# A change to a kernel

A Trainium2 kernel in raw Bass. Each change is traced through the code before it is run; then its result is given, and at the end why.

## The inputs

From the reference program:

~~~python
kernel_name = 'mk_perceiver_d1_seqx_r8_d3f6a2'
~~~

The reference program's inputs, by name, type and shape:

~~~text
x: float32 [1, 128, 512]
ctx_4096: float32 [1, 2048, 512]
mask_BxSxS2_ff0: float32 [1, 128, 2048]
L0_xattn_wq: float32 [512, 4096]
L0_xattn_wk: float32 [512, 1024]
L0_xattn_wv: float32 [512, 1024]
L0_xattn_wo: float32 [4096, 512]
L0_attn_in_proj_w: float32 [18560, 512]
L0_attn_conv_w: float32 [10240, 1, 4]
L0_attn_conv_b: float32 [10240]
L0_attn_dt_bias: float32 [128]
L0_attn_A_log: float32 [128]
L0_attn_D: float32 [128]
L0_attn_norm_weight: float32 [8192]
L0_attn_out_proj_w: float32 [512, 8192]
L0_ffn_weight_quantized: int32 [131072]
L0_ffn_weight_scales: float32 [512, 32]
L0_ffn_weight_zero_points: int32 [512, 32]
L0_ffn_bias: float32 [512]
~~~

## The kernel

This version passes the check below. Parts that the changes do not touch are left out, as marked.

~~~python
from contextlib import ExitStack
import numpy as np
import concourse.bass as bass
from concourse import mybir
F32 = mybir.dt.float32
F32R = mybir.dt.float32r
I32 = mybir.dt.int32
ALU = mybir.AluOpType
ACT = mybir.ActivationFunctionType
X_AXIS = mybir.AxisListType.X
P = 128
DM = 512
KC = DM // P
SK = 2048
KB = SK // 512
KT = SK // P
G = 8
HG = 4
DH = 128
# ... lines 20 to 30 left out
PAIRS = (slice(0, KC // 2), slice(KC // 2, KC))
# ... lines 32 to 37 stand in the diff
    if not isinstance(count, int) or count > 0:
# ... lines 39 to 41 left out
def build(nc, x, mask, ctx_t, rope_k_cos, rope_k_sin, rope_q_cos, rope_q_sin, wk, wv, wq, wo, w_dt, w_bc,
          w_hs, w_gate, w_out, conv_w, conv_b, dt_bias, a_log, d_skip, norm_w, q_packed, q_scale, q_zero,
          q_bias, out):
    with ExitStack() as whole:
        def sb(name, shape, dt=F32, scope=whole):
            return scope.enter_context(nc.sbuf_tensor(name, shape, dt))
# ... lines 48 to 55 left out
        ident = sb("ident", [P, P])
        ones = sb("ones", [P, P])
        upper = sb("upper", [P, P])
        ones_r = sb("ones_r", [P, P], F32R)
# ... lines 60 to 64 left out
        attn = ExitStack()
        ctx_hi = sb("ctx_hi", [P, KC, SK], F32R, attn)
# ... lines 67 to 72 stand in the diff
        sin_k = sb("sin_k", [P, SK], F32, attn)
        mask_sb = sb("mask_sb", [P, SK], F32, attn)
        pt_hi_01 = sb("pt_hi_01", [P, 2, 512], F32R, attn)
        pt_lo_01 = sb("pt_lo_01", [P, 2, 512], F32R, attn)
        third = ExitStack()
        sb("rope_a_first", [P, 512], F32, third)
        pt_hi_2 = sb("pt_hi_2", [P, 512], F32R, third)
# ... lines 80 to 102 stand in the diff
        cos_q = sb("cos_q", [P, DH // 2], F32, attn)
        sin_q = sb("sin_q", [P, DH // 2], F32, attn)
        block_max = sb("block_max", [P, HG, KB], F32, attn)
        neg_max = sb("neg_max", [P, HG], F32, attn)
        row_sum = sb("row_sum", [P, HG], F32, attn)
        inv_hi = sb("inv_hi", [P, HG], F32R, attn)
# ... lines 109 to 114 stand in the diff
        attn_lo = sb("attn_lo", [P, HG, P], F32R, output)
# ... lines 116 to 122 stand in the diff
        mam = ExitStack()
        arriving = ExitStack()
# ... lines 125 to 173 left out
        bank = [whole.enter_context(nc.psum_tensor(f"bank{i}", [P, 512], F32)) for i in range(8)]
        ring_a = bank[0:4]
        ring_b = bank[4:6]
        pv_bank, oq_bank = bank[6], bank[7]
        inv_sum, inv_lo = oq_bank[:, 0:HG], oq_bank[:, HG:2 * HG]
        dt_bank = bank[1]
# ... lines 180 to 197 stand in the diff
            bc_act_ready aT_mm step_decay_ready decay_rows_stored decay_in0 decay_in1 same_step_ready scan_ready g_mm gm_ready
# ... lines 199 to 203 left out
        s = {n: whole.enter_context(nc.semaphore(n)) for n in names}
# ... lines 205 to 210 stand in the diff
        @block.sync
        def _(sp):
            sp.dma_start(xres[:, :], x).then_inc(s["x_in"], 16)
            sp.dma_start(wk_raw[:, :, :], wk[0]).then_inc(s["wk_in"], 16)
            def load_context(b):
                sp.dma_start(ctx_raw[:, b, :, :], ctx_t[:, :, b * 512:(b + 1) * 512]).then_inc(ctx_in[b], 16)
            def load_rope_k(b):
                blk = slice(b * 512, (b + 1) * 512)
                sp.dma_start(cos_k[:, blk], rope_k_cos[:, blk]).then_inc(rope_k_in[b], 16)
# ... lines 220 to 260 stand in the diff
            sp.dma_start(w_dt_sb[:, :, :], w_dt).then_inc(s["dt_in"], 16)
# ... lines 262 to 307 left out
        def _(pe):
            def pairs(dst, left_hi, left_lo, right_hi, right_lo, first, last):
                pe.matmul(dst, left_hi, right_hi, start=first, stop=False)
                pe.matmul(dst, left_hi, right_lo, start=False, stop=False)
                return pe.matmul(dst, left_lo, right_hi, start=False, stop=last)
# ... lines 313 to 317 left out
            def first_head(g):
                return isinstance(g, int) and g == 0
            def project_k_block(g, b):
                if b == 0:
                    pe.wait_ge(s["wk_lo_ready"], g + 1)
                if not first_head(g):
                    pe.wait_ge(s["scores_masked"], HG * KB * g - KB + b + 1)
                for c in range(KC):
                    if first_head(g):
                        pe.wait_ge(s["ctx_lo_ready"], 2 * b + c // 2 + 1 if b < 2 else b + 3)
                    last = pairs(ring_a[b][:, :], wk_hi[:, c, :], wk_lo[:, c, :],
                                 ctx_hi[:, c, b * 512:(b + 1) * 512], ctx_lo[:, c, b * 512:(b + 1) * 512],
                                 c == 0, c == KC - 1)
                last.then_inc(s["kproj_ready"], 1)
# ... lines 332 to 400 stand in the diff
                    pe.wait_ge(s["last_exp"], t // 4 + 1)
# ... lines 402 to 404 left out
                last.then_inc(s["pT_mm"], 1)
            def attend(g, last_head):
                for t in range(KT + 2):
# ... lines 408 to 426 stand in the diff
                        last = pairs(pv_bank[:, :], v_hi[:, j, :], v_lo[:, j, :], pt_hi[j % 3], pt_lo[j % 3],
                                     j == 0, j == KT - 1)
                last.then_inc(s["pv_ready"], 1)
            def project_out(g):
                pe.wait_ge(s["wo_lo_ready"], g + 1)
                pe.wait_ge(s["attn_lo_ready"], g + 1)
                for h in range(HG):
                    last = pairs(oq_bank[:, :], attn_hi[:, h, :], attn_lo[:, h, :], wqo_hi[:, h, :], wqo_lo[:, h, :],
                                 h == 0, h == HG - 1)
# ... lines 436 to 464 stand in the diff
                for h in range(HG):
                    pe.wait_ge(s["attn_lo_ready"], G + h // 2)
# ... lines 467 to 590 left out
        def _(act):
# ... lines 592 to 600 stand in the diff
                    .then_inc(s["attn_hi_ready"], 1)
            def q_high(g):
                act.wait_ge(s["qT_mm"], g + 1)
                act.activation(qT_hi[:, :, :].rearrange("p h t -> p (h t)"), ring_b[0][:, :], ACT.Copy)\
# ... lines 605 to 642 stand in the diff
                        continue
                    act.activation(probs[:, h, :], probs[:, h, :], ACT.Exp, bias=neg_max[:, h:h + 1],
# ... lines 645 to 652 stand in the diff
                    act.activation(pt_hi[t % 3], ring_b[(t + 1) % 2][:, :], ACT.Copy).then_inc(s["pt_hi_ready"], 1)
# ... lines 654 to 661 stand in the diff
            act.wait_ge(first_ctx_in[0], 16)
            ctx_high(0, PAIRS[0])
            act.wait_ge(s["xnT_mm"], 1)
            act.activation(qx_hi[:, :, :].rearrange("p c t -> p (c t)"), oq_bank[:, :], ACT.Copy)\
# ... lines 666 to 699 stand in the diff
                act.wait_ge(s["attn_out_ready"], G + i)
                act.activation(attn_hi[:, 2 * i:2 * i + 2, :].rearrange("p h t -> p (h t)"),
                               probs[:, 1, 256 * i:256 * (i + 1)], ACT.Copy).then_inc(s["attn_hi_ready"], 1)
# ... lines 703 to 803 left out
        def _(dve):
            def half_stats(n, half):
                if n > 1:
                    dve.wait_ge(s["xres_half_added"], 2 * (n - 2) + half + 1)
                dve.bn_stats(stats[:, half, :], xres[:, HALVES[half]]).then_inc(s["norm_stats"], 1)
            def layer_norm(n):
                dve.wait_ge(s["norm_stats"], 2 * n)
                dve.bn_aggr(mean_var[:, :], stats[:, :, :].rearrange("p a b -> p (a b)")).then_inc(s["norm_agg"], 1)
# ... lines 812 to 870 stand in the diff
                        keep_wait_apart(dve)
                        dve.tensor_tensor_reduce(
                            out=probs[:, h, b * 512:(b + 1) * 512], in0=ring_a[b][:, :],
                            in1=mask_sb[:, b * 512:(b + 1) * 512], scale=1.0, scalar=LOWEST, op0=ALU.add, op1=ALU.max,
# ... lines 875 to 883 stand in the diff
                    dve.wait_ge(s["last_exp"], KB)
                    dve.tensor_reduce(row_sum[:, HG - 1:HG], block_max[:, HG - 1, :], X_AXIS, ALU.add)\
# ... lines 886 to 889 left out
                dve.tensor_scalar(inv_hi[:, :], inv_sum, 1.0, None, ALU.mult).then_inc(s["inv_hi_ready"], 1)
# ... lines 891 to 898 stand in the diff
                dve.wait_ge(s["pT_mm"], KT * g + 1)
                dve.tensor_tensor(diag_lo, ident[:, :].unsqueeze(1).broadcast_to([P, HG, P]),
                                  inv_lo.unsqueeze(2).broadcast_to([P, HG, P]), ALU.mult)\
                    .then_inc(s["diag_ready"], 1)
            def pt_low(g, last_head):
                for t in range(KT):
                    dve.wait_ge(s["pt_hi_ready"], KT * g + t + 1)
                    dve.tensor_tensor(pt_lo[t % 3], ring_b[(t + 1) % 2][:, :], pt_hi[t % 3].bitcast(F32), ALU.subtract)\
                        .then_inc(s["pt_lo_ready"], 1)
                    if t == sum_steps(last_head)[0]:
# ... lines 909 to 914 stand in the diff
                dve.tensor_tensor(probs[:, 1, 0:512], pv_bank[:, :], probs[:, 2, 0:512], ALU.mult)\
                    .then_inc(s["attn_out_ready"], 1)
            def add_out(g):
                dve.wait_ge(s["oproj_ready"], g + 1)
# ... lines 919 to 929 left out
            def ctx_low(b, i, pieces=slice(0, KC)):
                dve.wait_ge(s["ctx_hi_ready"], i)
                dve.tensor_tensor(ctx_lo[:, pieces, b * 512:(b + 1) * 512], ctx_raw[:, b, pieces, :],
                                  ctx_hi[:, pieces, b * 512:(b + 1) * 512].bitcast(F32), ALU.subtract)\
                    .then_inc(s["ctx_lo_ready"], 1)
            def first_k_rotate(b):
                dve.wait_ge(rope_k_in[b], 32)
                k_rotate(0, b)
            ctx_low(0, 1, PAIRS[0])
            dve.wait_ge(s["qx_hi_ready"], 1)
            dve.tensor_tensor(qx_lo[:, :, :].rearrange("p c t -> p (c t)"), oq_bank[:, :],
# ... lines 941 to 974 stand in the diff
            for i in range(2):
                two = slice(256 * i, 256 * (i + 1))
                dve.tensor_tensor(probs[:, 1, two], pv_bank[:, two], probs[:, 2, two], ALU.mult)\
                    .then_inc(s["attn_out_ready"], 1)
            for i in range(2):
                two = slice(2 * i, 2 * i + 2)
# ... lines 981 to 1050 left out
            def scan_decay(n, i):
                dve.wait_ge(decay_in[i], 16 * n + 16)
                for j in range(2):
                    heads = decay[:, i, 4 * j:4 * j + 4, :].rearrange("p h l -> p (h l)")
                    dve.tensor_tensor_scan(heads, heads, same_step_bank[:, :], 0.0, ALU.mult, ALU.max)\
                        .then_inc(s["scan_ready"], 1)
            def decay_products(n, i):
                for j in range(2):
                    heads = decay[:, i, 4 * j:4 * j + 4, :].rearrange("p h l -> p (h l)")
# ... lines 1060 to 1070 left out
            def scale_weights():
                dve.wait_ge(s["digits_off"], KC)
                for o in range(KC):
                    last = dve.tensor_tensor(weights[:, o, :].rearrange("p (g k) -> p g k", g=QG),
# ... lines 1075 to 1162 left out
        def _(pool):
# ... lines 1164 to 1168 left out
            def split_weight(raw, hi, lo, arrived, hi_done, lo_done, g):
                pool.wait_ge(arrived, 16 * (g + 1))
                keep_wait_apart(pool)
                pool.tensor_copy(hi[:, :, :], raw[:, :, :]).then_inc(hi_done, 1)
# ... lines 1173 to 1189 stand in the diff
                    .then_inc(done, 1)
            pool.memset(half_neg[:, :], -0.5).then_inc(s["consts_ready"], 1)
            pool.memset(ones[:, :], 1.0).then_inc(s["consts_ready"], 1)
            pool.wait_ge(s["consts_ready"], 2)
            pool.tensor_copy(ones_r[:, :], ones[:, :]).then_inc(s["ones_r_ready"], 1)
            pool.affine_select(out=ident[:, :], in_=ones[:, :], compare_op=ALU.is_equal, fill=0.0, base=0,
                               pattern=[[-1, P]], channel_multiplier=1).then_inc(s["consts_ready"], 1)
            pool.affine_select(out=upper[:, :], in_=ones[:, :], compare_op=ALU.is_ge, fill=0.0, base=0,
# ... lines 1198 to 1212 stand in the diff
                pool.tensor_tensor(w_out_lo[:, i, :, :], w_out_sb[:, i, :, :], w_out_hi[:, i, :, :].bitcast(F32),
                                   ALU.subtract).then_inc(s["wout_lo_ready"], 1)
# ... lines 1215 to 1247 left out
def _rope_tables():
    freq = _F(1.0) / _F(10000.0) ** (np.arange(0, DH, 2, dtype=_F) / _F(DH))
    angle = np.arange(SK, dtype=_F)[:, None] * freq[None, :].astype(_F)
    cos, sin = np.cos(angle.astype(np.float64)), np.sin(angle.astype(np.float64))
# ... lines 1252 to 1298 left out
~~~

## The check

Each version is built for the chip and then run in the instruction-level simulator with its race detector on. The run must end, and the outputs must be finite and agree with the reference within bounds. A version can fail by a data race, a semaphore race, a deadlock, NaN or inf, wrong values, a read of memory that it has not written, or a refusal by the build. The simulator fills memory that was never written with NaN and refuses most reads of bytes that still belong to an earlier tile. The race detector takes semaphore waits and drains, with what follows from them, as order. Queue order serves between TensorE's matmuls and transposes, except in the row-tile case below; on another engine it does not order a compute instruction's write after an earlier compute instruction's read, whatever the distance. It also counts as data races, when nothing orders them, two engines on one PSUM bank and 32-partition quadrant, reads included; two matmuls from different row tiles of one tiling mode into one bank and quadrant; and two Pool instructions in which different Q7 cores both read or both write the same 16 partitions, the cores being counted from each operand's start partition. A wait on an engine's compute instruction covers its earlier compute instructions. Most reads of SBUF or PSUM bytes last written under another tensor's name are refused, padding included.

## Change 1, to the kernel above

~~~diff
--- before.py
+++ after.py
@@ -32,6 +32,9 @@
 HALVES = (slice(0, DM // 2), slice(DM // 2, DM))
 EPS = 1e-5
 LOWEST = -3.4028234663852886e38
+ROPE_STEPS = (3, 5, 7, 9)
+def rope_slot(b):
+    return 1 if b == 0 else 0
 def sum_steps(last_head):
     return (11, 12, 14, 15) if last_head else (1, 4, 7, 8)
 def at_least(eng, sem, count):
@@ -67,6 +70,13 @@
         ctx_lo = sb("ctx_lo", [P, KC, SK], F32R, attn)
         k_hi = sb("k_hi", [P, SK], F32R, attn)
         k_lo = sb("k_lo", [P, SK], F32R, attn)
+        first_half = ExitStack()
+        wva_hi = sb("wva_hi", [P, KC, HG * DH], F32R, first_half)
+        arriving = ExitStack()
+        wva_raw = sb("wva_raw", [P, KC, HG * DH], F32, arriving)
+        arriving.close()
+        wva_lo = sb("wva_lo", [P, KC, HG * DH], F32R, first_half)
+        first_half.close()
         v_hi = sb("v_hi", [P, KT, DH], F32R, attn)
         v_lo = sb("v_lo", [P, KT, DH], F32R, attn)
         cos_k = sb("cos_k", [P, SK], F32, attn)
@@ -80,23 +90,17 @@
         sb("rope_b_first", [P, 512], F32, third)
         pt_lo_2 = sb("pt_lo_2", [P, 512], F32R, third)
         third.close()
-        diagonal = ExitStack()
-        diag_hi = sb("diag_hi", [P, HG, P], F32R, diagonal)
-        diagonal.close()
         rope_a = sb("rope_a", [P, 2, 512], F32, attn)
         rope_b = sb("rope_b", [P, 2, 512], F32, attn)
         pt_hi = [pt_hi_01[:, 0, :], pt_hi_01[:, 1, :], pt_hi_2[:, :]]
         pt_lo = [pt_lo_01[:, 0, :], pt_lo_01[:, 1, :], pt_lo_2[:, :]]
         wqo_hi = sb("wqo_hi", [P, KC, 512], F32R, attn)
         wk_hi = sb("wk_hi", [P, KC, DH], F32R, attn)
-        wv_hi = sb("wv_hi", [P, KC, DH], F32R, attn)
         arriving = ExitStack()
         wk_raw = sb("wk_raw", [P, KC, DH], F32, arriving)
-        wv_raw = sb("wv_raw", [P, KC, DH], F32, arriving)
         wqo_raw = sb("wqo_raw", [P, KC, 512], F32, arriving)
         arriving.close()
         wk_lo = sb("wk_lo", [P, KC, DH], F32R, attn)
-        wv_lo = sb("wv_lo", [P, KC, DH], F32R, attn)
         wqo_lo = sb("wqo_lo", [P, KC, 512], F32R, attn)
         qT_hi = sb("qT_hi", [P, HG, P], F32R, attn)
         qT_lo = sb("qT_lo", [P, HG, P], F32R, attn)
@@ -109,6 +113,13 @@
         stage = ExitStack()
         ctx_raw = sb("ctx_raw", [P, KB, KC, 512], F32, stage)
         stage.close()
+        second_half = ExitStack()
+        wvb_hi = sb("wvb_hi", [P, KC, HG * DH], F32R, second_half)
+        arriving = ExitStack()
+        wvb_raw = sb("wvb_raw", [P, KC, HG * DH], F32, arriving)
+        arriving.close()
+        wvb_lo = sb("wvb_lo", [P, KC, HG * DH], F32R, second_half)
+        second_half.close()
         output = ExitStack()
         sb("probs_of_three", [P, HG - 1, SK], F32, output)
         attn_hi = sb("attn_hi", [P, HG, P], F32R, output)
@@ -116,7 +127,7 @@
         output.close()
         turned = ExitStack()
         probs_r = sb("probs_r", [P, HG, SK], F32R, turned)
-        diag_lo = probs_r[:, :, 0:P]
+        diag_lo, diag_hi = probs_r[:, :, 0:P], probs_r[:, :, P:2 * P]
         turned.close()
         probs = sb("probs", [P, HG, SK], F32, attn)
         attn.close()
@@ -180,18 +191,20 @@
         bc_bank = [bank[0], bank[2], bank[3], bank[4]]
         last_step_bank = bank[1][:, MH:MH + P]
         same_step_bank = bank[7]
+        v_bank = [bank[5], bank[6]]
+        v_store = [nc.dram_tensor(f"v_{part}", (G // HG, KT, P, HG * DH), F32).ap() for part in ("high", "low")]
         decay_rows = nc.dram_tensor("decay_rows", (CH, HC * P), F32).ap()
         gm_bank = [bank[1], bank[5]]
         def ygT_bank(t, last_chunk):
             return bank[3] if last_chunk and t >= 2 else bank[4]
         def hs_bank(n, i):
             return bank[6] if isinstance(n, int) and n == 0 and i == 1 else bank[0]
-        names = """consts_ready ones_r_ready x_in mask_in tables_in bias_in wk_in wv_in
+        names = """consts_ready ones_r_ready x_in mask_in tables_in bias_in wk_in wva_in wvb_in v_in v_out0 v_out1
             wq_in wo_in out_stored xres_half_added norm_stats norm_agg norm_eps norm_rstd xn_ready xnT_mm xnT_ready
-            qx_hi_ready qx_lo_ready first_wq_hi first_wq_lo wq_hi_ready wq_lo_ready wo_hi_ready wo_lo_ready
-            attn_hi_ready attn_lo_ready ctx_hi_ready ctx_lo_ready wk_hi_ready wk_lo_ready wv_hi_ready wv_lo_ready
+            qx_hi_ready qx_lo_ready krope_sin qrope_sin wq_hi_ready wq_lo_ready wo_hi_ready wo_lo_ready
+            attn_hi_ready attn_lo_ready ctx_hi_ready ctx_lo_ready wk_hi_ready wk_lo_ready wva_hi_ready wva_lo_ready wvb_hi_ready wvb_lo_ready
             kproj_ready krope_mul krope_add k_hi_ready k_lo_ready qproj_ready qrope_mul qrope_add qT_mm qT_hi_ready
-            qT_lo_ready vproj_ready v_copied vT_mm v_hi_ready v_lo_ready scores_ready scores_masked neg_max_ready
+            qT_lo_ready v_mm v_hi_ready v_lo_ready scores_ready scores_masked neg_max_ready
             probs_ready pT_mm pt_hi_ready pt_lo_ready pv_ready inv_sum_ready inv_hi_ready inv_lo_ready diag_ready
             bcast_mm bcast_ready attn_out_ready oproj_ready res_added small_in dequant_in dt_in gate_in0 gate_in1
             hs_in0 hs_in1 wout_in0 wout_in1 dt_mm dt_step dt_act neg_a a_dt_ready bc_mm bc_tap bc_tap_added bc_conv
@@ -205,6 +218,7 @@
         first_ctx_in = [whole.enter_context(nc.semaphore(f"first_ctx_in{i}")) for i in range(2)]
         ctx_in = [whole.enter_context(nc.semaphore(f"ctx_in{b}")) for b in range(KB)]
         rope_k_in = [whole.enter_context(nc.semaphore(f"rope_k_in{b}")) for b in range(KB)]
+        v_out = [s["v_out0"], s["v_out1"]]
         gate_in, hs_in, wout_in, decay_in = ([s[f"{n}{i}"] for i in range(2)]
                                              for n in ("gate_in", "hs_in", "wout_in", "decay_in"))
         block = whole.enter_context(nc.Block())
@@ -220,41 +234,60 @@
                 sp.dma_start(sin_k[:, blk], rope_k_sin[:, blk]).then_inc(rope_k_in[b], 16)
             for i, two in enumerate(PAIRS):
                 sp.dma_start(ctx_raw[:, 0, two, :], ctx_t[:, two, 0:512]).then_inc(first_ctx_in[i], 16)
-            sp.dma_start(wqo_raw[:, :, :], wq[0]).then_inc(s["wq_in"], 16)
+            for h in range(HG):
+                sp.dma_start(wva_raw[:, :, h * DH:(h + 1) * DH], wv[h]).then_inc(s["wva_in"], 16)
             load_context(1)
-            sp.dma_start(cos_q[:, :], rope_q_cos).then_inc(s["tables_in"], 16)
-            sp.dma_start(sin_q[:, :], rope_q_sin).then_inc(s["tables_in"], 16)
             load_rope_k(0)
-            sp.dma_start(wv_raw[:, :, :], wv[0]).then_inc(s["wv_in"], 16)
             load_context(2)
             load_rope_k(1)
             load_context(3)
+            sp.dma_start(wqo_raw[:, :, :], wq[0]).then_inc(s["wq_in"], 16)
+            sp.dma_start(cos_q[:, :], rope_q_cos).then_inc(s["tables_in"], 16)
+            sp.dma_start(sin_q[:, :], rope_q_sin).then_inc(s["tables_in"], 16)
             load_rope_k(2)
             load_rope_k(3)
             sp.dma_start(mask_sb[:, :], mask).then_inc(s["mask_in"], 16)
+            sp.wait_ge(s["ctx_lo_ready"], 4)
+            for h in range(HG):
+                sp.dma_start(wvb_raw[:, :, h * DH:(h + 1) * DH], wv[HG + h]).then_inc(s["wvb_in"], 16)
+            def store_v(tile):
+                half, t = tile // KT, tile % KT
+                sp.wait_ge(s["v_lo_ready"], tile + 1)
+                for store, part in zip(v_store, (pt_hi, pt_lo)):
+                    sp.dma_start(store[half, t, :, :], part[tile % 2].bitcast(F32)).then_inc(v_out[tile % 2], 16)
+            def load_v(half, h):
+                for store, part in zip(v_store, (v_hi, v_lo)):
+                    sp.dma_start(part[:, :, :].bitcast(F32), store[half, :, :, h * DH:(h + 1) * DH].rearrange("t p d -> p t d"))\
+                        .then_inc(s["v_in"], 16)
+            for tile in range(KT):
+                store_v(tile)
+            sp.wait_ge(s["kproj_ready"], KB)
+            sp.dma_start(wk_raw[:, :, :], wk[1]).then_inc(s["wk_in"], 16)
+            for slot in range(2):
+                sp.wait_ge(v_out[slot], 32 * KT // 2)
+            load_v(0, 0)
+            for tile in range(KT, 2 * KT):
+                store_v(tile)
             sp.wait_ge(s["qproj_ready"], 1)
             sp.dma_start(wqo_raw[:, :, :], wq[1]).then_inc(s["wq_in"], 16)
-            sp.wait_ge(s["kproj_ready"], KB)
-            sp.dma_start(wk_raw[:, :, :], wk[1]).then_inc(s["wk_in"], 16)
-            sp.wait_ge(s["vproj_ready"], KB)
-            sp.dma_start(wv_raw[:, :, :], wv[1]).then_inc(s["wv_in"], 16)
-            with sp.Fori(2, G) as g:
-                sp.wait_ge(s["qproj_ready"], g)
-                sp.dma_start(wqo_raw[:, :, :], wo[g - 2]).then_inc(s["wo_in"], 16)
-                sp.wait_ge(s["kproj_ready"], KB * g)
-                sp.dma_start(wk_raw[:, :, :], wk[g]).then_inc(s["wk_in"], 16)
-                sp.wait_ge(s["vproj_ready"], KB * g)
-                sp.dma_start(wv_raw[:, :, :], wv[g]).then_inc(s["wv_in"], 16)
-                sp.wait_ge(s["oproj_ready"], g - 1)
-                sp.dma_start(wqo_raw[:, :, :], wq[g]).then_inc(s["wq_in"], 16)
-            sp.wait_ge(s["qproj_ready"], G)
-            sp.dma_start(wqo_raw[:, :, :], wo[G - 2]).then_inc(s["wo_in"], 16)
-            sp.wait_ge(s["oproj_ready"], G - 1)
+            for slot in range(2):
+                sp.wait_ge(v_out[slot], 32 * KT)
+            for g in range(G - 1):
+                sp.wait_ge(s["qproj_ready"], g + 2)
+                sp.dma_start(wqo_raw[:, :, :], wo[g]).then_inc(s["wo_in"], 16)
+                if g + 2 < G:
+                    sp.wait_ge(s["kproj_ready"], KB * (g + 2))
+                    sp.dma_start(wk_raw[:, :, :], wk[g + 2]).then_inc(s["wk_in"], 16)
+                sp.wait_ge(s["pv_ready"], g + 1)
+                load_v((g + 1) // HG, (g + 1) % HG)
+                sp.wait_ge(s["oproj_ready"], g + 1)
+                if g + 2 < G:
+                    sp.dma_start(wqo_raw[:, :, :], wq[g + 2]).then_inc(s["wq_in"], 16)
             sp.dma_start(wqo_raw[:, :, :], wo[G - 1]).then_inc(s["wo_in"], 16)
             def load_decay(c, slot):
                 sp.dma_start(decay[:, slot, :, :].rearrange("p h l -> p (h l)"),
                              decay_rows[c, :].partition_broadcast(P)).then_inc(decay_in[slot], 16)
-            sp.wait_ge(s["vproj_ready"], KB * G)
+            sp.wait_ge(s["kproj_ready"], KB * G)
             for i in range(BCC):
                 ring, sem = (w_gate_sb, gate_in) if i < 2 else (w_out_sb, wout_in)
                 sp.dma_start(ring[:, i % 2, :, :], w_bc[i]).then_inc(sem[i % 2], 16)
@@ -332,69 +365,48 @@
             def project_q(g):
                 if first_head(g):
                     pe.wait_ge(s["qx_lo_ready"], 1)
+                pe.wait_ge(s["wq_lo_ready"], g + 1)
                 for c in range(KC):
-                    if first_head(g) and c == 0:
-                        pe.wait_ge(s["first_wq_lo"], 1)
-                    elif c == (2 if first_head(g) else 0):
-                        pe.wait_ge(s["wq_lo_ready"], g + 1)
                     last = pairs(oq_bank[:, :], qx_hi[:, c, :], qx_lo[:, c, :], wqo_hi[:, c, :], wqo_lo[:, c, :],
                                  c == 0, c == KC - 1)
                 last.then_inc(s["qproj_ready"], 1)
             def transpose_q(g):
                 pe.wait_ge(s["qrope_add"], g + 1)
                 if not first_head(g):
-                    pe.wait_ge(s["v_lo_ready"], KB * g - 1)
+                    pe.wait_ge(s["pt_lo_ready"], KT * (g - 1))
                 for h in range(HG):
-                    last = pe.transpose(ring_b[0][:, h * P:(h + 1) * P], rope_a[:, 0, h * P:(h + 1) * P], ident[:, :])
+                    last = pe.transpose(ring_b[0][:, h * P:(h + 1) * P], rope_a[:, 1, h * P:(h + 1) * P], ident[:, :])
                 last.then_inc(s["qT_mm"], 1)
-            def project_qk_and_first_v(g):
-                project_k_block(g, 0)
-                project_q(g)
-                project_k_block(g, 1)
-                transpose_q(g)
-                project_k_block(g, 2)
-                project_k_block(g, 3)
-                project_v_block(g, 0)
-            def project_v_block(g, b):
-                if b == 0:
-                    pe.wait_ge(s["wv_lo_ready"], g + 1)
-                pe.wait_ge(s["krope_mul"], KB * g + b + 1)
+            def project_v(tile):
+                t = tile % KT
+                if tile < KT:
+                    right_hi, right_lo = wva_hi, wva_lo
+                else:
+                    right_hi, right_lo = wvb_hi, wvb_lo
+                    pe.wait_ge(s["wvb_lo_ready"], 1)
+                if tile >= 2:
+                    pe.wait_ge(s["v_lo_ready"], tile - 1)
                 for c in range(KC):
-                    last = pairs(ring_a[b][:, :], wv_hi[:, c, :], wv_lo[:, c, :],
-                                 ctx_hi[:, c, b * 512:(b + 1) * 512], ctx_lo[:, c, b * 512:(b + 1) * 512],
-                                 c == 0, c == KC - 1)
-                last.then_inc(s["vproj_ready"], 1)
-            def transpose_v_block(g, b):
-                pe.wait_ge(s["v_copied"], KB * g + b + 1)
-                if b == 0:
-                    if first_head(g):
-                        pe.wait_ge(s["qT_lo_ready"], 1)
-                    else:
-                        pe.wait_ge(s["pt_lo_ready"], KT * g)
-                if b >= 2:
-                    pe.wait_ge(s["v_lo_ready"], KB * g + b - 1)
-                for t in range(4):
-                    last = pe.transpose(ring_b[b % 2][:, t * P:(t + 1) * P], rope_b[:, b % 2, t * P:(t + 1) * P],
-                                        ident[:, :])
-                last.then_inc(s["vT_mm"], 1)
-            def scores(g):
+                    if tile == 0:
+                        pe.wait_ge(s["wva_lo_ready"], c // 2 + 1)
+                    keys = slice(t * P, (t + 1) * P)
+                    last = pairs(v_bank[tile % 2][:, :], ctx_hi[:, c, keys], ctx_lo[:, c, keys], right_hi[:, c, :],
+                                 right_lo[:, c, :], c == 0, c == KC - 1)
+                last.then_inc(s["v_mm"], 1)
+            def scores(g, heads):
                 pe.wait_ge(s["qT_lo_ready"], g + 1)
-                for h in range(HG):
+                for h in heads:
                     for b in range(KB):
                         j = KB * h + b
                         if h == 0:
                             pe.wait_ge(s["k_lo_ready"], KB * g + b + 1)
-                            pe.wait_ge(s["v_copied"], KB * g + b + 1)
                         else:
                             pe.wait_ge(s["scores_masked"], HG * KB * g + j - KB + 1)
                         pairs(ring_a[b][:, :], qT_hi[:, h, :], qT_lo[:, h, :], k_hi[:, b * 512:(b + 1) * 512],
                               k_lo[:, b * 512:(b + 1) * 512], True, True).then_inc(s["scores_ready"], 1)
-                    if h == 0:
-                        transpose_v_block(g, KB - 1)
             def transpose_probs(g, t, last_head):
                 if t == 0:
                     pe.wait_ge(s["probs_ready"], HG * (g + 1) - last_head)
-                    pe.wait_ge(s["v_lo_ready"], KB * (g + 1))
                 elif t >= 2:
                     pe.wait_ge(s["pt_lo_ready"], KT * g + t - 1)
                 if last_head and t % 4 == 0:
@@ -408,19 +420,19 @@
                     if t == 1 and not last_head:
                         pe.wait_ge(s["qT_lo_ready"], g + 2)
                     if t == 2 and not last_head:
-                        project_v_block(g + 1, 1)
+                        project_k_block(g + 1, KB - 1)
+                    if t == 2:
+                        pe.wait_ge(s["v_in"], 32 * (g + 1))
                     if t < KT:
                         transpose_probs(g, t, last_head)
                     if t == sum_steps(last_head)[2]:
                         if first_head(g) or not isinstance(g, int):
                             pe.wait_ge(s["ones_r_ready"], 1)
                         pe.wait_ge(s["diag_ready"], g + 1)
-                        pe.matmul(oq_bank[:, :].rearrange("p (h t) -> p h t", h=HG), ones_r[:, :], diag_hi[:, :, :],
+                        pe.matmul(oq_bank[:, :].rearrange("p (h t) -> p h t", h=HG), ones_r[:, :], diag_hi,
                                   start=True, stop=False)
                         pe.matmul(oq_bank[:, :].rearrange("p (h t) -> p h t", h=HG), ones_r[:, :], diag_lo,
                                   start=False, stop=True).then_inc(s["bcast_mm"], 1)
-                    if t == KT + 1 and not last_head:
-                        project_v_block(g + 1, 2)
                     if t >= 2:
                         j = t - 2
                         pe.wait_ge(s["pt_lo_ready"], KT * g + j + 1)
@@ -436,29 +448,28 @@
                 last.then_inc(s["oproj_ready"], 1)
             pe.wait_ge(s["consts_ready"], 4)
             transpose_norm(1)
-            project_k_block(0, 0)
-            project_q(0)
-            project_k_block(0, 1)
-            transpose_q(0)
-            project_v_block(0, 0)
-            project_k_block(0, 2)
-            project_v_block(0, 1)
-            project_k_block(0, 3)
-            project_v_block(0, 2)
-            project_v_block(0, 3)
-            transpose_v_block(0, 0)
-            transpose_v_block(0, 1)
-            transpose_v_block(0, 2)
+            for b in range(KB):
+                project_k_block(0, b)
+                for t in range(4):
+                    project_v(4 * b + t)
+            for t in range(KT):
+                if t == KT // 2:
+                    project_q(0)
+                if t == 3 * KT // 4:
+                    transpose_q(0)
+                project_v(KT + t)
+            scores(0, range(1))
             with pe.Fori(0, G - 1) as g:
-                scores(g)
-                project_qk_and_first_v(g + 1)
+                scores(g, range(1, HG))
+                project_k_block(g + 1, 0)
+                project_k_block(g + 1, 1)
+                project_q(g + 1)
+                project_k_block(g + 1, 2)
+                transpose_q(g + 1)
                 attend(g, False)
-                transpose_v_block(g + 1, 0)
-                project_v_block(g + 1, 3)
-                transpose_v_block(g + 1, 1)
+                scores(g + 1, range(1))
                 project_out(g)
-                transpose_v_block(g + 1, 2)
-            scores(G - 1)
+            scores(G - 1, range(1, HG))
             attend(G - 1, True)
             pe.wait_ge(s["wo_lo_ready"], G)
             for dst, cols in zip((oq_bank, bank[0]), HALVES):
@@ -592,9 +603,6 @@
             def wq_high(g):
                 act.wait_ge(s["wq_in"], 16 * (g + 1))
                 act.activation(wqo_hi[:, :, :], wqo_raw[:, :, :], ACT.Copy).then_inc(s["wq_hi_ready"], 1)
-            def wo_high(g):
-                act.wait_ge(s["wo_in"], 16 * (g + 1))
-                act.activation(wqo_hi[:, :, :], wqo_raw[:, :, :], ACT.Copy).then_inc(s["wo_hi_ready"], 1)
             def attn_high(g):
                 act.wait_ge(s["attn_out_ready"], g + 1)
                 act.activation(attn_hi[:, :, :].rearrange("p h t -> p (h t)"), probs[:, 1, 0:512], ACT.Copy)\
@@ -605,38 +613,21 @@
                     .then_inc(s["qT_hi_ready"], 1)
             def k_high(g, b):
                 act.wait_ge(s["krope_add"], KB * g + b + 1)
-                act.activation(k_hi[:, b * 512:(b + 1) * 512], rope_a[:, (b + 1) % 2, :], ACT.Copy)\
+                act.activation(k_hi[:, b * 512:(b + 1) * 512], rope_a[:, rope_slot(b), :], ACT.Copy)\
                     .then_inc(s["k_hi_ready"], 1)
-            def q_and_k_high(g):
-                k_high(g, 0)
-                q_high(g)
-                k_high(g, 1)
-                wo_high(g - 1)
-                k_high(g, 2)
-                k_high(g, 3)
-            def v_copy(g, b):
-                act.wait_ge(s["vproj_ready"], KB * g + max(b, 2 * (b % 2)) + 1)
-                act.wait_ge(s["krope_add"], KB * g + KB)
-                if b >= 2:
-                    act.wait_ge(s["vT_mm"], KB * g + b - 1)
-                act.activation(rope_b[:, b % 2, :], ring_a[b][:, :], ACT.Copy).then_inc(s["v_copied"], 1)
-            def v_high(g, b):
-                act.wait_ge(s["vT_mm"], KB * g + b + 1)
-                act.activation(v_hi[:, 4 * b:4 * b + 4, :].rearrange("p t d -> p (t d)"), ring_b[b % 2][:, :],
-                               ACT.Copy).then_inc(s["v_hi_ready"], 1)
-            def v_rest(g):
-                for b in range(KB - 1):
-                    v_high(g, b)
-                    if b == 0 and not (isinstance(g, int) and g == 0):
-                        attn_high(g - 1)
-                    if b + 2 < KB:
-                        v_copy(g, b + 2)
+            def v_high(tile):
+                act.wait_ge(s["v_mm"], tile + 1)
+                if tile >= 2:
+                    act.wait_ge(v_out[tile % 2], 32 * (tile // 2))
+                act.activation(pt_hi[tile % 2], v_bank[tile % 2][:, :], ACT.Copy).then_inc(s["v_hi_ready"], 1)
             def last_exp_block(b):
                 h, blk = HG - 1, slice(b * 512, (b + 1) * 512)
                 act.activation(probs[:, h, blk], probs[:, h, blk], ACT.Exp, bias=neg_max[:, h:h + 1],
                                accum_out=block_max[:, h, b:b + 1]).then_inc(s["last_exp"], 1)
             def exps(g, last_head):
                 for h in range(HG):
+                    if h == 1 and not last_head:
+                        wq_high(g + 1)
                     act.wait_ge(s["neg_max_ready"], HG * g + h + 1)
                     if last_head and h == HG - 1:
                         last_exp_block(0)
@@ -645,8 +636,8 @@
                                    accum_out=row_sum[:, h:h + 1]).then_inc(s["probs_ready"], 1)
             def pt_high(g, last_head):
                 for t in range(KT):
-                    if t == 2:
-                        act.wait_ge(s["k_lo_ready"], KB * (g + (1 if last_head else 2)))
+                    if t == 2 and not last_head:
+                        act.wait_ge(s["qT_mm"], g + 2)
                     if last_head and t % 4 == 2 and t // 4 < KB - 1:
                         last_exp_block(t // 4 + 1)
                     act.wait_ge(s["pT_mm"], KT * g + t + 1)
@@ -654,8 +645,8 @@
                     if t == sum_steps(last_head)[3]:
                         act.wait_ge(s["bcast_mm"], g + 1)
                         act.activation(probs[:, 2, 0:512], oq_bank[:, :], ACT.Copy).then_inc(s["bcast_ready"], 1)
-                if not last_head:
-                    v_copy(g + 1, 1)
+                    if t == 11 and not last_head:
+                        k_high(g + 1, KB - 1)
             def ctx_high(b, pieces=slice(0, KC)):
                 act.activation(ctx_hi[:, pieces, b * 512:(b + 1) * 512], ctx_raw[:, b, pieces, :], ACT.Copy)\
                     .then_inc(s["ctx_hi_ready"], 1)
@@ -666,34 +657,47 @@
                 .then_inc(s["qx_hi_ready"], 1)
             act.wait_ge(first_ctx_in[1], 16)
             ctx_high(0, PAIRS[1])
-            act.wait_ge(s["wq_in"], 16)
-            for two, done in zip(PAIRS, (s["first_wq_hi"], s["wq_hi_ready"])):
-                act.activation(wqo_hi[:, two, :], wqo_raw[:, two, :], ACT.Copy).then_inc(done, 1)
+            act.wait_ge(s["wva_in"], 64)
+            for two in PAIRS:
+                act.activation(wva_hi[:, two, :], wva_raw[:, two, :], ACT.Copy).then_inc(s["wva_hi_ready"], 1)
             act.wait_ge(ctx_in[1], 16)
             ctx_high(1, PAIRS[0])
             ctx_high(1, PAIRS[1])
+            v_high(0)
             act.wait_ge(ctx_in[2], 16)
             ctx_high(2)
+            v_high(1)
             k_high(0, 0)
-            q_high(0)
             act.wait_ge(ctx_in[3], 16)
             ctx_high(3)
+            v_high(2)
+            v_high(3)
+            wq_high(0)
+            v_high(4)
             k_high(0, 1)
+            v_high(5)
+            act.wait_ge(s["wvb_in"], 64)
+            act.activation(wvb_hi[:, :, :], wvb_raw[:, :, :], ACT.Copy).then_inc(s["wvb_hi_ready"], 1)
+            v_high(6)
+            v_high(7)
+            v_high(8)
             k_high(0, 2)
+            for tile in range(9, 13):
+                v_high(tile)
             k_high(0, 3)
-            v_copy(0, 0)
-            v_copy(0, 1)
-            v_rest(0)
+            for tile in range(13, KT + 3 * KT // 4):
+                v_high(tile)
+            q_high(0)
+            for tile in range(KT + 3 * KT // 4, 2 * KT):
+                v_high(tile)
             with act.Fori(0, G - 1) as g:
-                v_high(g, KB - 1)
-                wq_high(g + 1)
                 exps(g, False)
-                q_and_k_high(g + 1)
-                v_copy(g + 1, 0)
+                k_high(g + 1, 0)
+                k_high(g + 1, 1)
+                q_high(g + 1)
+                k_high(g + 1, 2)
                 pt_high(g, False)
-                v_rest(g + 1)
-            v_high(G - 1, KB - 1)
-            wo_high(G - 1)
+                attn_high(g)
             exps(G - 1, True)
             pt_high(G - 1, True)
             for i in range(2):
@@ -812,59 +816,62 @@
                 dve.wait_ge(s["norm_rstd"], n)
                 dve.tensor_scalar(xn[:, :], xres[:, :], mean_var[:, 0:1], rstd[:, 0:1], ALU.subtract, ALU.mult)\
                     .then_inc(s["xn_ready"], 1)
+            def k_rotate_step(g, b, step):
+                blk, slot = slice(b * 512, (b + 1) * 512), rope_slot(b)
+                if step == 0:
+                    dve.wait_ge(s["kproj_ready"], KB * g + b + 1)
+                    if b == 0 and not (isinstance(g, int) and g == 0):
+                        dve.wait_ge(s["pv_ready"], g - 1)
+                    if b == 1 and not (isinstance(g, int) and g == 0):
+                        dve.wait_ge(s["k_lo_ready"], KB * g)
+                    if b >= 2:
+                        dve.wait_ge(s["k_lo_ready"], KB * g + b)
+                    dve.tensor_tensor(rope_b[0:64, slot, :], ring_a[b][64:128, :], sin_k[64:128, blk], ALU.mult)
+                elif step == 1:
+                    dve.tensor_tensor(rope_b[64:128, slot, :], ring_a[b][0:64, :], sin_k[0:64, blk], ALU.mult)\
+                        .then_inc(s["krope_sin"], 1)
+                elif step == 2:
+                    dve.wait_ge(s["krope_sin"], KB * g + b + 1)
+                    dve.tensor_tensor(ring_a[b][:, :], ring_a[b][:, :], cos_k[:, blk], ALU.mult)\
+                        .then_inc(s["krope_mul"], 1)
+                else:
+                    dve.wait_ge(s["krope_mul"], KB * g + b + 1)
+                    dve.tensor_tensor(rope_a[:, slot, :], ring_a[b][:, :], rope_b[:, slot, :], ALU.add)\
+                        .then_inc(s["krope_add"], 1)
             def k_rotate(g, b):
-                blk, slot = slice(b * 512, (b + 1) * 512), (b + 1) % 2
-                dve.wait_ge(s["kproj_ready"], KB * g + b + 1)
-                if b == 0 and not (isinstance(g, int) and g == 0):
-                    dve.wait_ge(s["k_lo_ready"], KB * g)
-                    dve.wait_ge(s["vT_mm"], KB * g)
-                if b == 1:
-                    dve.wait_ge(s["qT_mm"], g + 1)
-                if b >= 2:
-                    dve.wait_ge(s["k_lo_ready"], KB * g + b - 1)
-                dve.tensor_tensor(rope_a[:, slot, :], ring_a[b][:, :], cos_k[:, blk], ALU.mult)
-                dve.tensor_tensor(rope_b[0:64, slot, :], ring_a[b][64:128, :], sin_k[64:128, blk], ALU.mult)
-                dve.tensor_tensor(rope_b[64:128, slot, :], ring_a[b][0:64, :], sin_k[0:64, blk], ALU.mult)\
-                    .then_inc(s["krope_mul"], 1)
-                dve.wait_ge(s["krope_mul"], KB * g + b + 1)
-                dve.tensor_tensor(rope_a[:, slot, :], rope_a[:, slot, :], rope_b[:, slot, :], ALU.add)\
-                    .then_inc(s["krope_add"], 1)
+                for step in range(4):
+                    k_rotate_step(g, b, step)
             def q_rotate(g):
                 dve.wait_ge(s["qproj_ready"], g + 1)
+                dve.wait_ge(s["k_lo_ready"], KB * g + 1)
                 q = oq_bank[:, :].rearrange("p (h two d) -> p h two d", h=HG, two=2)
-                qb = rope_b[:, 0, :].rearrange("p (h two d) -> p h two d", h=HG, two=2)
+                qb = rope_b[:, 1, :].rearrange("p (h two d) -> p h two d", h=HG, two=2)
                 cos = cos_q[:, :].unsqueeze(1).broadcast_to([P, 2 * HG, DH // 2])
                 sin = sin_q[:, :].unsqueeze(1).broadcast_to([P, HG, DH // 2])
-                dve.tensor_tensor(rope_a[:, 0, :].rearrange("p (h d) -> p h d", d=DH // 2),
-                                  oq_bank[:, :].rearrange("p (h d) -> p h d", d=DH // 2), cos, ALU.mult)
                 dve.scalar_tensor_tensor(qb[:, :, 0, :], q[:, :, 1, :], -1.0, sin, ALU.mult, ALU.mult)
-                dve.tensor_tensor(qb[:, :, 1, :], q[:, :, 0, :], sin, ALU.mult).then_inc(s["qrope_mul"], 1)
+                dve.tensor_tensor(qb[:, :, 1, :], q[:, :, 0, :], sin, ALU.mult).then_inc(s["qrope_sin"], 1)
+                dve.wait_ge(s["qrope_sin"], g + 1)
+                dve.tensor_tensor(oq_bank[:, :].rearrange("p (h d) -> p h d", d=DH // 2),
+                                  oq_bank[:, :].rearrange("p (h d) -> p h d", d=DH // 2), cos, ALU.mult)\
+                    .then_inc(s["qrope_mul"], 1)
                 dve.wait_ge(s["qrope_mul"], g + 1)
-                dve.tensor_tensor(rope_a[:, 0, :], rope_a[:, 0, :], rope_b[:, 0, :], ALU.add)\
+                dve.tensor_tensor(rope_a[:, 1, :], oq_bank[:, :], rope_b[:, 1, :], ALU.add)\
                     .then_inc(s["qrope_add"], 1)
             def q_low(g):
                 dve.wait_ge(s["qT_hi_ready"], g + 1)
                 dve.tensor_tensor(qT_lo[:, :, :].rearrange("p h t -> p (h t)"), ring_b[0][:, :],
                                   qT_hi[:, :, :].rearrange("p h t -> p (h t)").bitcast(F32), ALU.subtract)\
                     .then_inc(s["qT_lo_ready"], 1)
-            def q_and_k(g):
-                k_rotate(g, 0)
-                q_rotate(g)
-                k_rotate(g, 1)
-                q_low(g)
-                k_rotate(g, 2)
-                k_rotate(g, 3)
-            def v_low(g, b):
-                dve.wait_ge(s["v_hi_ready"], KB * g + b + 1)
-                dve.tensor_tensor(v_lo[:, 4 * b:4 * b + 4, :].rearrange("p t d -> p (t d)"), ring_b[b % 2][:, :],
-                                  v_hi[:, 4 * b:4 * b + 4, :].rearrange("p t d -> p (t d)").bitcast(F32),
-                                  ALU.subtract).then_inc(s["v_lo_ready"], 1)
+            def v_low(tile):
+                dve.wait_ge(s["v_hi_ready"], tile + 1)
+                dve.tensor_tensor(pt_lo[tile % 2], v_bank[tile % 2][:, :], pt_hi[tile % 2].bitcast(F32), ALU.subtract)\
+                    .then_inc(s["v_lo_ready"], 1)
             def row_max(g, h):
                 dve.wait_ge(s["scores_masked"], HG * KB * g + KB * (h + 1))
                 dve.tensor_reduce(neg_max[:, h:h + 1], block_max[:, h, :], X_AXIS, ALU.max, negate=True)\
                     .then_inc(s["neg_max_ready"], 1)
-            def mask_scores(g):
-                for h in range(HG):
+            def mask_scores(g, heads):
+                for h in heads:
                     for b in range(KB):
                         dve.wait_ge(s["mask_in"], 16)
                         dve.wait_ge(s["scores_ready"], HG * KB * g + KB * h + b + 1)
@@ -875,9 +882,8 @@
                             accum_out=block_max[:, h, b:b + 1]).then_inc(s["scores_masked"], 1)
                         if b == 0 and h > 0:
                             row_max(g, h - 1)
-                    if h == 0:
-                        v_low(g, KB - 1)
-                row_max(g, HG - 1)
+                if HG - 1 in heads:
+                    row_max(g, HG - 1)
             def inverse_sums(g, last_head):
                 dve.wait_ge(s["probs_ready"], HG * (g + 1) - last_head)
                 if last_head:
@@ -891,8 +897,8 @@
                 dve.wait_ge(s["inv_hi_ready"], g + 1)
                 dve.tensor_tensor(inv_lo, inv_sum, inv_hi[:, :].bitcast(F32), ALU.subtract)\
                     .then_inc(s["inv_lo_ready"], 1)
-                dve.wait_ge(s["k_lo_ready"], KB * (g + (1 if last_head else 2)))
-                dve.tensor_tensor(diag_hi[:, :, :], ident[:, :].unsqueeze(1).broadcast_to([P, HG, P]),
+                dve.wait_ge(s["pT_mm"], KT * g + 2)
+                dve.tensor_tensor(diag_hi, ident[:, :].unsqueeze(1).broadcast_to([P, HG, P]),
                                   inv_sum.unsqueeze(2).broadcast_to([P, HG, P]), ALU.mult)
             def inverse_sums_low(g):
                 dve.wait_ge(s["inv_lo_ready"], g + 1)
@@ -909,6 +915,8 @@
                         inverse_sums(g, last_head)
                     if t == sum_steps(last_head)[1]:
                         inverse_sums_low(g)
+                    if not last_head and t in ROPE_STEPS:
+                        k_rotate_step(g + 1, KB - 1, ROPE_STEPS.index(t))
             def scale_out(g):
                 dve.wait_ge(s["bcast_ready"], g + 1)
                 dve.wait_ge(s["pv_ready"], g + 1)
@@ -941,34 +949,51 @@
                               qx_hi[:, :, :].rearrange("p c t -> p (c t)").bitcast(F32), ALU.subtract)\
                 .then_inc(s["qx_lo_ready"], 1)
             ctx_low(0, 2, PAIRS[1])
-            for two, high, low in zip(PAIRS, ("first_wq_hi", "wq_hi_ready"), ("first_wq_lo", "wq_lo_ready")):
-                dve.wait_ge(s[high], 1)
-                dve.tensor_tensor(wqo_lo[:, two, :], wqo_raw[:, two, :], wqo_hi[:, two, :].bitcast(F32), ALU.subtract)\
-                    .then_inc(s[low], 1)
+            for i, two in enumerate(PAIRS):
+                dve.wait_ge(s["wva_hi_ready"], i + 1)
+                dve.tensor_tensor(wva_lo[:, two, :], wva_raw[:, two, :], wva_hi[:, two, :].bitcast(F32), ALU.subtract)\
+                    .then_inc(s["wva_lo_ready"], 1)
             ctx_low(1, 3, PAIRS[0])
+            v_low(0)
             ctx_low(1, 4, PAIRS[1])
+            v_low(1)
             first_k_rotate(0)
+            v_low(2)
+            ctx_low(2, 5)
+            v_low(3)
+            v_low(4)
+            first_k_rotate(1)
+            v_low(5)
+            ctx_low(3, 6)
+            for tile in range(6, 9):
+                v_low(tile)
+            first_k_rotate(2)
+            for tile in range(9, 13):
+                v_low(tile)
+            first_k_rotate(3)
+            for tile in range(13, KT + KT // 2):
+                v_low(tile)
             dve.wait_ge(s["tables_in"], 32)
             q_rotate(0)
-            ctx_low(2, 5)
-            first_k_rotate(1)
+            for tile in range(KT + KT // 2, KT + 3 * KT // 4):
+                v_low(tile)
             q_low(0)
-            ctx_low(3, 6)
-            first_k_rotate(2)
-            first_k_rotate(3)
-            for b in range(KB - 1):
-                v_low(0, b)
+            for tile in range(KT + 3 * KT // 4, 2 * KT):
+                v_low(tile)
+            mask_scores(0, range(1))
             with dve.Fori(0, G - 1) as g:
-                mask_scores(g)
-                q_and_k(g + 1)
+                mask_scores(g, range(1, HG))
+                k_rotate(g + 1, 0)
+                k_rotate(g + 1, 1)
+                q_rotate(g + 1)
+                k_rotate(g + 1, 2)
+                q_low(g + 1)
                 pt_low(g, False)
                 scale_out(g)
-                v_low(g + 1, 0)
                 attn_low(g)
-                v_low(g + 1, 1)
+                mask_scores(g + 1, range(1))
                 add_out(g)
-                v_low(g + 1, 2)
-            mask_scores(G - 1)
+            mask_scores(G - 1, range(1, HG))
             pt_low(G - 1, True)
             dve.wait_ge(s["bcast_ready"], G)
             dve.wait_ge(s["pv_ready"], G)
@@ -1173,17 +1198,17 @@
                 pool.wait_ge(hi_done, g + 1)
                 pool.tensor_tensor(lo[:, :, :], raw[:, :, :], hi[:, :, :].bitcast(F32), ALU.subtract)\
                     .then_inc(lo_done, 1)
-            def k_low(g):
-                for b in range(KB):
+            def k_low(g, blocks):
+                for b in blocks:
                     blk = slice(b * 512, (b + 1) * 512)
                     pool.wait_ge(s["k_hi_ready"], KB * g + b + 1)
-                    pool.tensor_tensor(k_lo[:, blk], rope_a[:, (b + 1) % 2, :], k_hi[:, blk].bitcast(F32),
+                    pool.tensor_tensor(k_lo[:, blk], rope_a[:, rope_slot(b), :], k_hi[:, blk].bitcast(F32),
                                        ALU.subtract)\
                         .then_inc(s["k_lo_ready"], 1)
             def split_wk(g):
                 split_weight(wk_raw, wk_hi, wk_lo, s["wk_in"], s["wk_hi_ready"], s["wk_lo_ready"], g)
-            def split_wv(g):
-                split_weight(wv_raw, wv_hi, wv_lo, s["wv_in"], s["wv_hi_ready"], s["wv_lo_ready"], g)
+            def split_wo(g):
+                split_weight(wqo_raw, wqo_hi, wqo_lo, s["wo_in"], s["wo_hi_ready"], s["wo_lo_ready"], g)
             def wqo_low(hi_ready, done, g):
                 pool.wait_ge(hi_ready, g + 1)
                 pool.tensor_tensor(wqo_lo[:, :, :], wqo_raw[:, :, :], wqo_hi[:, :, :].bitcast(F32), ALU.subtract)\
@@ -1198,15 +1223,24 @@
                                pattern=[[1, P]], channel_multiplier=-1).then_inc(s["consts_ready"], 1)
             norm_scale(1)
             split_wk(0)
-            split_wv(0)
-            k_low(0)
+            k_low(0, range(1))
+            for c in range(KC):
+                pool.wait_ge(s["wq_hi_ready"], 1)
+                last = pool.tensor_tensor(wqo_lo[:, c, :], wqo_raw[:, c, :], wqo_hi[:, c, :].bitcast(F32), ALU.subtract)
+            last.then_inc(s["wq_lo_ready"], 1)
+            k_low(0, range(1, 2))
+            for c in range(KC):
+                pool.wait_ge(s["wvb_hi_ready"], 1)
+                last = pool.tensor_tensor(wvb_lo[:, c, :], wvb_raw[:, c, :], wvb_hi[:, c, :].bitcast(F32), ALU.subtract)
+            last.then_inc(s["wvb_lo_ready"], 1)
+            k_low(0, range(2, KB))
             with pool.Fori(1, G) as g:
                 split_wk(g)
                 wqo_low(s["wq_hi_ready"], s["wq_lo_ready"], g)
-                split_wv(g)
-                k_low(g)
-                wqo_low(s["wo_hi_ready"], s["wo_lo_ready"], g - 1)
-            wqo_low(s["wo_hi_ready"], s["wo_lo_ready"], G - 1)
+                k_low(g, range(KB - 1))
+                split_wo(g - 1)
+                k_low(g, range(KB - 1, KB))
+            split_wo(G - 1)
             norm_scale(2)
             def out_low(n, i):
                 pool.wait_ge(s["wout_hi_ready"], 2 * n + i + 1)
~~~

### Trace

1. Hunks in order.
- Constants: `ROPE_STEPS`, and `rope_slot` (block 0 to slot 1, others to slot 0).
- SBUF: `wva_*` under `v_hi`/`v_lo`, `wvb_*` under `probs`; `wv_*` and the old `diag_hi` go, and `diag_hi` becomes a view of `probs_r`.
- PSUM/DRAM: `v_bank` = banks 5 and 6; `v_store` is two DRAM tensors. New semaphores include `v_in`, `v_out0`, `v_out1`, `wva_*`, `wvb_*`, `krope_sin`, `qrope_sin`, `v_mm`.
- SP: loads of V weights, `store_v`, `load_v`, unrolled head loop.
- PE: `project_v(tile)` for 32 tiles, `scores` by heads, `project_k_block(g + 1, KB - 1)` inside `attend`.
- ACT: `v_high(tile)` into `pt_hi[tile % 2]`; `k_high` of block 3 at t = 11.
- DVE: stepped `k_rotate`, `v_low` into `pt_lo[tile % 2]`, new order.
- Pool: `k_low(g, blocks)`, `split_wo`.

2. Aliases of the V weights. `wva_hi` takes 2048 fp32 per partition, the size of `v_hi`; `wva_raw` and `wva_lo` share the next 2048, the size of `v_lo`. Does `load_v(0, 0)` overwrite weights still read by PE? SP waits `v_out[slot]` >= 32 * 16 // 2 = 256 for both slots, which is 8 tiles of 32 each, so tiles 0 to 15 are stored. Each store followed `v_lo_ready`, hence `v_mm`. Closed. `wvb_hi` and `wvb_raw` cover `ctx_raw` blocks 0 and 1 (2048 fp32 each); `sp.wait_ge(s["ctx_lo_ready"], 4)` covers the four context pieces of these blocks. `mask_scores(0, range(1))` writes `probs` only after `scores_ready`, which PE raises after tile 31. Fine.

3. The prologue as a possible deadlock. PE runs k0, v0..v3, k1, v4... Tile 2 waits `v_lo_ready` 1; DVE has `v_low(0)` after `ctx_low(1, 3, ...)`, whose input ACT makes before `v_high(0)`. `v_high(2)` waits `v_out[0]` >= 32: SP passes `ctx_lo_ready` 4 and stores tile 0. Tile 16 waits `wvb_lo_ready`: Pool reaches it after `k_low(0, range(1, 2))`, which needs `k_high(0, 1)`, after `v_high(4)`. `project_q(0)` comes before tile 24, `q_rotate(0)` after `v_low(23)`; `transpose_q(0)` comes before tile 28, and `q_low(0)` after `v_low(27)`. All advance.

4. Rope slots. `rope_a` slot 1 lies over `pt_hi_2` and `rope_b` slot 1 over `pt_lo_2` (the `third` stack). q uses slot 1 after block 0: `dve.wait_ge(s["k_lo_ready"], KB * g + 1)` shows ACT and Pool done with `rope_a` slot 1. Is the t = 2 write into `pt_hi_2` safe? `act.wait_ge(s["qT_mm"], g + 2)` puts it after PE's read of the rotated q; `pt_lo_2` follows through `pt_hi_ready`. Slot 0, used by block 3 during `attend`, is not aliased. For g' = 1, b = 1 waits `k_lo_ready` 4, and blocks 2 and 3 wait 6 and 7. Ordered.

5. Block 3 inside `attend`. PE projects it at t = 2; DVE steps run at t = 3, 5, 7, 9; ACT's `k_high` is at t = 11 and needs DVE's t = 9, which needs `pt_hi_ready` for t = 9. No cycle. Pool's `split_wo(g - 1)` before it needs `wo_in`, issued once `qproj_ready` reaches g + 1 for Pool's g. It resolves.

6. `diag_hi` in `probs_r[:, :, P:2 * P]`. It overwrites the columns that transpose t = 1 reads; `dve.wait_ge(s["pT_mm"], KT * g + 2)` covers transposes 0 and 1. ACT's later write of `probs[:, 2, 0:512]` follows `bcast_mm`. Sound.

7. Staging buffers `pt_hi[0..1]`, `pt_lo[0..1]` within the V phase. `v_high(tile)` waits `v_out[tile % 2]` >= 32 * (tile // 2). Tile 2: 32, tile 0 stored. Tile 17: 256, tiles 1..15 odd, 8 stores. Tile 30: 480, tiles 0..28 even. Tile 31: 480, tiles 1..29 odd. Both DMAs of one tile share a semaphore, but only the full 32 is awaited, and the next tile of that slot is not stored before it. Reuse between V tiles is ordered.

8. What about reuse after tiles 30 and 31? The next writer of `pt_hi[0]` is `pt_high(0, False)` at t = 0: `act.activation(pt_hi[t % 3], ring_b[(t + 1) % 2][:, :], ACT.Copy)`, behind `act.wait_ge(s["pT_mm"], KT * g + t + 1)`, value 1. The reader is SP's `sp.dma_start(store[half, t, :, :], part[tile % 2].bitcast(F32))` for tile 30. An order needs `v_out0` >= 512 to reach ACT.

Only one place waits for that: SP's `sp.wait_ge(v_out[slot], 32 * KT)`. ACT's own greatest wait is 480. So the order must travel through a DMA that SP issues after it: `wo[0]`, `wk[2]`, `load_v(0, 1)`, `wq[2]` and later.

9. Does any of these feed `pT_mm` 1? PE's `transpose_probs(0, 0)` waits `probs_ready` 4; before it PE waited for `wk_lo_ready` 2, `wq_lo_ready` 2, `scores_masked` and `qrope_add` 2. `wk[1]` is issued before the second half's stores. `wq[1]` is issued after those stores are issued, but before the 512 waits: `sp.wait_ge(s["qproj_ready"], 1)` then the `wq[1]` DMA, then the waits. `wo[0]` reaches only Pool's `split_wo(0)`, after `k_low(1, range(KB - 1))`, and nothing ahead of t = 0 waits on `split_wo(0)` or the k block behind it. `v_in` is awaited at t = 2 with 32, met by `load_v(0, 0)`, issued before tile 16's store. No chain exists.

10. Could `wq[1]` landing after the store on the same SP queue serve? The Trainium skill's DMA page says completion is not FIFO per issuing engine and that only the completion semaphore gives an order. So ACT's write at t = 0 and the tile 30 store's read of `pt_hi[0]` are unordered. The same holds for tile 31 and `pt_hi[1]` at t = 1, and for DVE's `pt_lo` writes, which follow only `pt_hi_ready`. In time the stores finish long before, so values would stay right, but the detector judges by order.

11. PSUM, briefly. Tile 30 sits in bank 5, which t = 0 overwrites, and tile 31 in `pv_bank`. DVE's `v_low` reads precede its `scores_masked` increments, on which `probs_ready` rests. `project_k_block(g + 1, 3)` on bank 3 waits for `scores_masked` of the last head. Clean.

12. V in DRAM: `load_v(1, ...)` follows the 512 waits, and head loads follow `pv_ready`. Clean. `mask_scores(g + 1, range(1))` writes only head 0 of `probs`, while `attn_hi`/`attn_lo` lie in head 3. Clean.

13. Weighing: the one fault found is the missing wait between the last two V stores and the first probability tiles written into the same staging buffers. It does not depend on timing in a detector that judges by order. The forecast is a data race at head 0's first `pt_hi` write. The remaining doubt is whether unprinted lines carry another order, though `v_out` is new and all its waits are printed.

Verdict before the run: it fails with a data race (chance of passing: 17 in 100).

### Result

The version passed the check.

## Why change 1 passed

A near version failed with a data race:

~~~text
RaceCondition: Single-core race (core 0)
WRITE(bank0) without proper synchronization with prior op READ(bank0) which is DVE instruction #14, but this WRITE is only synchronized with DVE instructions through #9.
Prior Instruction I-2810 : DVE TensorTensor wait:S[kproj_ready]>=1 out=[dt.float32@rope_b_set+512:[[1024, 64], [1, 512]]] in=[dt.float32@bank0_set+32768:[[512, 64], [1, 512]], dt.float32@sin_k_set+131072:[[2048, 64], [1, 512]]] op=AluOpType.mult 
Current Instruction I-2812 : DVE TensorTensor out=[dt.float32@bank0_set:[[512, 128], [1, 512]]] in=[dt.float32@bank0_set:[[512, 128], [1, 512]], dt.float32@cos_k_set:[[2048, 128], [1, 512]]] op=AluOpType.mult  update:S[krope_mul]++1
~~~

From that version to this one:

~~~diff
--- before.py
+++ after.py
@@ -202,5 +202,5 @@
         names = """consts_ready ones_r_ready x_in mask_in tables_in bias_in wk_in wva_in wvb_in v_in v_out0 v_out1
             wq_in wo_in out_stored xres_half_added norm_stats norm_agg norm_eps norm_rstd xn_ready xnT_mm xnT_ready
-            qx_hi_ready qx_lo_ready wq_hi_ready wq_lo_ready wo_hi_ready wo_lo_ready
+            qx_hi_ready qx_lo_ready krope_sin qrope_sin wq_hi_ready wq_lo_ready wo_hi_ready wo_lo_ready
             attn_hi_ready attn_lo_ready ctx_hi_ready ctx_lo_ready wk_hi_ready wk_lo_ready wva_hi_ready wva_lo_ready wvb_hi_ready wvb_lo_ready
             kproj_ready krope_mul krope_add k_hi_ready k_lo_ready qproj_ready qrope_mul qrope_add qT_mm qT_hi_ready
@@ -829,6 +829,8 @@
                     dve.tensor_tensor(rope_b[0:64, slot, :], ring_a[b][64:128, :], sin_k[64:128, blk], ALU.mult)
                 elif step == 1:
-                    dve.tensor_tensor(rope_b[64:128, slot, :], ring_a[b][0:64, :], sin_k[0:64, blk], ALU.mult)
+                    dve.tensor_tensor(rope_b[64:128, slot, :], ring_a[b][0:64, :], sin_k[0:64, blk], ALU.mult)\
+                        .then_inc(s["krope_sin"], 1)
                 elif step == 2:
+                    dve.wait_ge(s["krope_sin"], KB * g + b + 1)
                     dve.tensor_tensor(ring_a[b][:, :], ring_a[b][:, :], cos_k[:, blk], ALU.mult)\
                         .then_inc(s["krope_mul"], 1)
@@ -848,5 +850,6 @@
                 sin = sin_q[:, :].unsqueeze(1).broadcast_to([P, HG, DH // 2])
                 dve.scalar_tensor_tensor(qb[:, :, 0, :], q[:, :, 1, :], -1.0, sin, ALU.mult, ALU.mult)
-                dve.tensor_tensor(qb[:, :, 1, :], q[:, :, 0, :], sin, ALU.mult)
+                dve.tensor_tensor(qb[:, :, 1, :], q[:, :, 0, :], sin, ALU.mult).then_inc(s["qrope_sin"], 1)
+                dve.wait_ge(s["qrope_sin"], g + 1)
                 dve.tensor_tensor(oq_bank[:, :].rearrange("p (h d) -> p h d", d=DH // 2),
                                   oq_bank[:, :].rearrange("p (h d) -> p h d", d=DH // 2), cos, ALU.mult)\
~~~

The riskiest place is the cosine product, which now works in place in PSUM. Step 2 of `k_rotate_step` writes `ring_a[b]` over the operand that steps 0 and 1 read for the sine products; the earlier kernel wrote that product to `rope_a`, so nothing overwrote the bank there.

The near version lacked `dve.wait_ge(s["krope_sin"], KB * g + b + 1)`. Its message pairs I-2810, reading bank0 from partition 64 (step 0, after `kproj_ready` >= 1), with I-2812, writing all of bank0 and incrementing `krope_mul` (step 2). The write was synchronized with DVE only through #9; the read is #14. The rule comes from the check's text: off TensorE, queue order does not order a compute instruction's write after an earlier compute instruction's read.

Here step 1 increments `krope_sin`, and a wait on it covers step 0 as well. For head 0, block 0 the wait is for 1. Blocks rotate 0, 1, 2, 3 within each head, so the count matches, block 3's delayed steps included.

`q_rotate` has the same shape on `oq_bank`; `qrope_sin` with `g + 1` guards it. The near run stopped at the first pair, so a failure of the q twin alone is not run.

On a chip. No chip run of this version is shown, and a pass in the simulator leaves that open.

The trace in hindsight. Step 10 is wrong. It dismissed `wq[1]` with "completion is not FIFO per issuing engine", but the hazard is a write after the stores' read. The DMA page says that within one queue of one SDMA engine, once a later descriptor completes, an earlier one has finished reading.

`wq[1]` follows the stores of tiles 30 and 31 on SP. With 128 partitions as the slowest dimension, both DMAs likely use all 16 engines. ACT itself waits for it: `exps(0, False)` calls `wq_high(1)` at h == 1, whose `act.wait_ge(s["wq_in"], 16 * (g + 1))` asks 32, before `pt_high(0, False)`. So step 8's claim that the order "must travel through a DMA that SP issues after it" is false, and step 13's forecast falls with it; step 9's "No chain exists" holds only for the DMAs issued after the 512 waits. DVE's `pt_lo` writes follow through `pt_hi_ready`. That the detector credits this same chain is likely; the pass shows no race there.

Steps 4 and 5 discussed the rope slots and timing but never tested the in-place write to `ring_a[b]`; `krope_sin` appears only in step 1's list.

To carry over. When a product is moved in place into a PSUM bank, check that a semaphore wait or an explicit drain covers every earlier same-engine read of the bytes it overwrites. When a buffer that a DMA reads is reused, check whether the writer waits on a later DMA of the same queue and engines, which by the DMA page implies that the read has finished.
